# A change to a kernel

A Trainium2 kernel in raw Bass. Each change is traced through the code before it is run; then its result is given, and at the end why.

## The inputs

From the reference program:

~~~python
kernel_name = 'mk_adaln_d2_jaxref_r8_ace0a3'
~~~

The reference program's inputs, by name, type and shape:

~~~text
L0_attn_x: float32 [1, 1024, 512]
L0_attn_A_log: float32 [512, 16]
L0_attn_D: float32 [512]
L0_attn_x_proj_w: float32 [48, 512]
L0_attn_dt_proj_w: float32 [512, 16]
L0_attn_dt_proj_b: float32 [512]
L0_ffn_base_W: float32 [512, 512]
L0_ffn_base_b: float32 [512]
L0_ffn_router_W: float32 [15, 512]
L0_ffn_router_b: float32 [15]
L0_ffn_A: float32 [8, 16, 512]
L0_ffn_B: float32 [8, 512, 16]
L0_ffn_expert_map: int32 [15]
L0_c: float32 [1, 512]
L0_wmod: float32 [512, 3072]
L1_attn_w_attn: float32 [512, 1536]
L1_attn_b_attn: float32 [1536]
L1_attn_w_proj: float32 [512, 512]
L1_attn_b_proj: float32 [512]
L1_ffn_w_gate: float32 [1376, 512]
L1_ffn_w_up: float32 [1376, 512]
L1_ffn_w_down: float32 [512, 1376]
L1_c: float32 [1, 512]
L1_wmod: float32 [512, 3072]
~~~

## The kernel

This version passes the check below. Parts that the changes do not touch are left out, as marked.

~~~python
import math
from contextlib import ExitStack
import numpy as np
import concourse.bass as bass
from concourse import mybir
SQRT_HALF = 0.5 ** 0.5
P = 128
T, D = 1024, 512
NT, DC = T // P, D // P
HALF = 512
NS, RANK = 16, 16
E, R, NR = 8, 16, 15
NH, HD = 32, 16
GH = 4
NG = NH // GH
INTER = 1376
IC = (INTER + P - 1) // P
EPS = 1e-5
QK_ORDER = ((0, 0), (4, 0), (1, 0), (5, 0), (0, 1), (4, 1), (1, 1), (5, 1),
            (2, 0), (6, 0), (3, 0), (7, 0), (2, 1), (6, 1), (3, 1), (7, 1))
S_QK = 11
QK_FIRST = 2
LEAD = 12
MAGIC = 12582912.0
LOW = -3e38
ATT_K = 96
ATT_R = 3
ATT_A = 24
ATT_S = ATT_K + ATT_A
ATT_ALL = ATT_S + ATT_R
PARTS_Q = (0, 0, 1, 1, 0, 2)
PARTS_K = (0, 1, 0, 1, 2, 0)
# ... lines 33 to 36 left out
ALU = mybir.AluOpType
ACT = mybir.ActivationFunctionType
AX = mybir.AxisListType.X
UNITS = (
    ((0, 0, 512, 0),),
    ((1, 128, 384, 0), (3, 384, 128, 384)),
    ((0, 512, 512, 0),),
    ((2, 256, 256, 0), (6, 768, 256, 256)),
    ((1, 512, 512, 0),),
    ((2, 512, 512, 0),),
    ((3, 512, 512, 0),),
    ((4, 512, 512, 0),),
    ((5, 640, 384, 0), (7, 896, 128, 384)),
)
NU = len(UNITS)
FU = NU * GH
U_A = 3
SUNITS = tuple(u for i in range(NT) for u in
               [(None, i, kb) for kb in range(i // 4 * 4, i + 1)] + [(j, i, 0) for j in range(GH) if i >= 4])
SU = len(SUNITS)
assert SU == FU
S_ALL = NG * SU
S_PRO = SU + LEAD
T_AT = 4
S_RING, S_POS, T_POS = [], [], []
for n_ in range(S_ALL + 1):
    if (n_ % SU == T_AT and n_ > SU) or n_ == S_ALL:
        T_POS.append(len(S_RING))
        S_RING.append(("T", len(T_POS) - 1))
    if n_ < S_ALL:
        S_POS.append(len(S_RING))
        S_RING.append(("S", n_))
C_BANK, B_BANK, DA_BANK = 4, 5, 6
def program(nc, a, out):
    ctx = ExitStack()
    with ctx:
        KB = 1024
        base = 16512
        def at(name, kb, shape, dt=F32, off=0):
            return nc.alloc_sbuf_tensor_at(name, shape, dt, offset=base + int(kb * KB) + off)
        x_tok = at("x_tok", 0, [P, NT, D])
        xn = at("xn", 16, [P, 2, D])
# ... lines 79 to 82 left out
        def tiny(name, shape, dt=F32):
            n = int(np.prod(shape[1:])) * (2 if dt == BF16 else 4)
            t = nc.alloc_sbuf_tensor_at(name, shape, dt, offset=base + small[0])
            small[0] += (n + 31) // 32 * 32
            assert small[0] <= 30 * KB
            return t
        identf = tiny("identf", [P, P])
        identb = tiny("identb", [P, P], BF16)
        sel = tiny("sel", [96, 2 * NS], BF16)
        ones = tiny("ones", [P, P])
# ... lines 93 to 108 left out
        F_AT, H_AT, WP_AT, G_AT = 32, 80, 96, 104
# ... lines 110 to 112 left out
        OT = at("OT", F_AT + 43, [P, T])
        hT = at("hT", H_AT, [P, DC, T])
        AO = at("AO", H_AT, [P, NT, D])
# ... lines 116 to 124 left out
        RG = G_AT + 72
# ... lines 126 to 148 left out
        emapi = at("emapi", RG + 23, [P, NR], I32)
        emapf = at("emapf", RG + 23, [P, NR], F32, off=64)
        rb = at("rb", RG + 23, [P, NR], F32, off=128)
        rsum8 = at("rsum8", RG + 23, [P, 4, NT], F32, off=256)
        hw = at("hw", G_AT + 40, [P, NT, P])
        hwT = at("hwT", G_AT + 44, [P, T])
        yst = at("yst", G_AT + 48, [P, 2, D])
        bbc = at("bbc", G_AT + 52, [P, D])
        qkf = at("qkf", G_AT + 40, [P, 2, HALF])
        qkp = at("qkp", G_AT + 44, [P, 3, 3, HALF], BF16)
        vbc = at("vbc", 16, [P, D])
        V = at("V", G_AT + 70, [P, NT, NH, 32])
        prob = at("prob", G_AT, [P, 4, GH, HALF])
        stack = [at("stack0", G_AT + 54, [P, 2, GH, T], BF16), at("stack1", F_AT + 22, [P, 2, GH, T], BF16),
                 at("stack2", G_AT + 32, [P, 2, GH, T], BF16)]
        negm = at("negm", G_AT + 102, [P, P], BF16)
        mrow = at("mrow", 30, [P, NT, GH, NT])
        rr = at("rr", 31, [P, GH * NT])
        rd = at("rd", 31, [GH * NT, P], off=128)
        r3 = at("r3", G_AT + 53, [GH * NT, 3, P], BF16)
        rec = at("rec", 31, [P, 2, 4, GH], off=640)
        AOT = at("AOT", G_AT + 54, [P, DC, T])
        bpc = at("bpc", 18, [P, D])
        f_e = at("f_e", G_AT, [P, 2, HALF])
        f_r = at("f_r", G_AT + 4, [P, 2, HALF])
        f_y = at("f_y", G_AT + 8, [P, 2, HALF])
        f_s = at("f_s", G_AT + 12, [P, 2, HALF])
        f_a = at("f_a", G_AT + 16, [P, 2, HALF])
        f_m = at("f_m", G_AT + 20, [P, 2, HALF])
        wd = at("wd", G_AT + 24, [P, IC, D])
        inter = at("inter", G_AT + 46, [P, IC, T], BF16)
        wdp = at("wdp", G_AT + 68, [P, 3, IC, D], BF16)
        ps = ctx.enter_context(nc.psum_tensor("ps", [P, 8, HALF], F32))
        parts_dram = nc.dram_tensor("parts_dram", (3, 2 * D, T), BF16, kind="Internal").ap()
        sems = {}
        def sem(name):
            if name not in sems:
                sems[name] = ctx.enter_context(nc.semaphore(name))
            return sems[name]
        for n in ("in_c in_x0 in_x1 in_wb in_w1 in_id in_misc in_l0 in_lf in_attn in_proj in_gate in_up in_down wd_p0 wd_p1 wd_p2 wd_r0 wd_r1 in_att "
                  "c_exp c_silu mod_prod mod_add mod_mm mod_done mod_ev mod_ga mod_c1 mod_r1 negA setup "
                  "ln_ve ln_rstd ln_norm ln_tr ln_hT "
                  "xp_mm xp_in xp_bc dt_mm sp_rd sp_e sp_w sp_ln sp_z sp_u sp_w1 sp_g sp_cl sp_pu dg "
                  "b_mm c_mm c_evac b_evac da_done dbx_done dbx3_done scan_done st_done hc_done sum_done y_done ym yt "
                  "x0 ar_mm r_soft r_exp hw_done hw_tr hw_evac f0_mm f0_y x1 x1pre bias0 "
                  "qk_mm qk_evac qk_split v_mm v_done "
                  "s_mm m_done r_part rec_done r_rdy rt_mm rt_evac st_mm exp_done pv_done ot_evac ot_tr ao_done v_ones "
                  "aot_tr aot_evac pj_mm pj_y x2 x2pre bias1 "
                  "g_mm f_exp f_sgn f_y0 f_out dn_mm dn_y0 dn_sgn dn_y dn_done out_dma dchain pchain achain").split():
            sem(n)
        in_wa = [sem(f"in_wa{k}") for k in range(DC)]
        qk_wr = [sem(f"qk_wr{i}") for i in range(3)]
        stk = [sem(f"stk{i}") for i in range(3)]
        rrow = [sem(f"rrow{i}") for i in range(3)]
        S = sems
        block = ctx.enter_context(nc.Block())
        def half(h):
            return slice(h * HALF, (h + 1) * HALF)
        def tile(t):
            return slice(t * P, (t + 1) * P)
        def s_steps(t, k):
            early = 16 - S_QK
            return early + (S_PRO - early) * (t * DC + k + 1) // (NT * DC)
        def qk_bank(i):
            return i if i < 4 else 4 + i % 4
        def ln_bank(l, h):
            return 4 * (1 - h) if l == 0 else 4 * h
        def pj_bank(t):
            return (0, 1, 2, 6, 4, 5, 7, 6)[t]
        N_ALL = 2 * NS
        def dbx_count(n, c):
            return n * DC + c + 1 if n < NS else NS * DC + (n - NS) * (DC - 1) + c + 1
        def prep_act(n):
            return range(3 * (n - 1), min(3 * n, 7 * DC)) if 1 <= n < NS else range(0)
        PREP = ((0, 0), (0, 1), (1, 0), (2, 0), (3, 0), (0, 2), (1, 1), (2, 1), (3, 1), (0, 3), (1, 2), (2, 2), (3, 2),
                (1, 3), (2, 3), (3, 3))
        CLAMP = {5: 0, 6: 1, 9: 2, 12: 3}
        def prep_pool(n):
            return PREP[16 * (n - 4) // 12:16 * (n - 3) // 12] if 4 <= n < NS else ()
        def prod_act(n):
            return range(3 * (n - NS - 1), min(3 * (n - NS), 6 * DC)) if n > NS else range(0)
        def M_of(i):
            return min(P, INTER - (i % IC) * P)
        @block.sync
        def _(sp):
            def load(dst, src, s):
                sp.dma_start(dst, src).then_inc(s, 16)
# ... lines 236 to 266 left out
            def load_rows(s):
                for j in range(GH):
                    load(stack[s][ATT_K:ATT_S, 0, j, :].bitcast(U16), a["qconst"], S["in_att"])
                    load(stack[s][ATT_S:ATT_ALL, 1, j, :].bitcast(U16), a["kones"], S["in_att"])
# ... lines 271 to 275 left out
            def load_stack(g, pairs=(0, 1)):
                for a_ in pairs:
                    pair = slice(2 * a_, 2 * a_ + 2)
                    for o, order in ((0, PARTS_Q), (1, PARTS_K)):
                        for b, part in enumerate(order):
                            at_ = o * D + (g * GH + a_ * 2) * HD
                            load(stack[g % 3][16 * b:16 * b + 16, o, pair, :],
                                 parts_dram[part, at_:at_ + 2 * HD, :].rearrange("(h d) t -> d h t", d=HD), stk[g % 3])
                    load(stack[g % 3][ATT_K:ATT_S, 1, pair, :].bitcast(U16),
                         a["alibi"][g * GH + 2 * a_:g * GH + 2 * a_ + 2, :, :].rearrange("h r t -> r h t"), stk[g % 3])
# ... lines 286 to 295 left out
            for i in range(3):
                sp.wait_ge(qk_wr[i], 16 * 3 * len(range(i, 16, 3)))
            def load_shift(g):
                sp.wait_ge(S["rt_evac"], g + 1)
                for r in range(3):
                    load(stack[g % 3][ATT_S + r:ATT_S + r + 1, 0, :, :]
                         .rearrange("o h (i c) -> o (h i) c", c=P), r3[:, r, :], rrow[g % 3])
# ... lines 303 to 306 left out
            for g in range(NG):
                if g + 1 < NG:
                    load_shift(g + 1)
                sp.wait_ge(S["st_mm"], FU * (g + 1))
                if g + 3 < NG:
                    load_stack(g + 3)
            load(wu[:], a["wu"].rearrange("(k p) n -> p k n", p=P), S["in_up"])
            sp.wait_ge(S["pv_done"], NG * NU)
            sp.wait_ge(S["ao_done"], 2 * NG)
            load(wd[:, 0:IC - 1, :], a["wd"][0:(IC - 1) * P, :].rearrange("(k p) n -> p k n", p=P), S["in_down"])
            load(wd[0:INTER - (IC - 1) * P, IC - 1, :], a["wd"][(IC - 1) * P:INTER, :], S["in_down"])
            for t in range(NT):
                sp.wait_ge(S["dn_done"], t + 1)
                sp.dma_start(out[tile(t), :], x_tok[:, t, :]).then_inc(S["out_dma"], 16)
            sp.wait_ge(S["out_dma"], 16 * NT)
        @block.gpsimd
        def _(pool):
            n = [0]
            def link(ins):
                n[0] += 1
                ins.then_inc(S["pchain"], 1)
                pool.wait_ge(S["pchain"], n[0])
            pool.memset(ones[:], 1.0).then_inc(S["setup"], 1)
            link(pool.memset(mhalf[:], -0.5))
            def ln_rstd(l, h):
                pool.wait_ge(S["ln_ve"], 2 * l + h + 1)
                pool.tensor_tensor(rstd[:, 4 * h:4 * h + 4], veps[:, 4 * h:4 * h + 4], mhalf[:, 0:4], ALU.pow) \
                    .then_inc(S["ln_rstd"], 1)
            def pre_add(l, s, row):
                for t in range(NT):
                    pool.wait_ge(S["ln_norm"], NT * l + t + 1)
                    pool.tensor_tensor(x_tok[:, t, :], x_tok[:, t, :], row, ALU.add).then_inc(S[s], 1)
            ln_rstd(0, 0)
            ln_rstd(0, 1)
            def mod_sum(dst, src):
                pool.dma_start(wmod[:, dst, :], wmod[:, src, :], accum_op=ALU.add, max_dma_last_dim=1536) \
                    .then_inc(S["mod_add"], 16)
            def prepare(step, c):
# ... lines 345 to 352 left out
                elif step == 2:
                    pool.wait_ge(S["pchain"], n[0])
                    pool.tensor_tensor(dt, dt, lg, ALU.add).then_inc(S["pchain"], 1)
                    n[0] += 1
                else:
                    pool.wait_ge(S["pchain"], n[0])
                    pool.tensor_tensor(uT[:, c, half(1)], dt, hT[:, c, half(1)], ALU.mult).then_inc(S["sp_pu"], 1)
            def driven(m):
                pool.wait_ge(S["b_evac"], m - NS + 1)
                pool.tensor_tensor(dB3[m % 2], uT[:, DC - 1, half(1)], B_sb[:], ALU.mult).then_inc(S["dbx3_done"], 1)
            for m in range(N_ALL):
# ... lines 364 to 378 left out
                for c in range(DC):
# ... lines 380 to 383 left out
                    pool.tensor_tensor(hC[:, c, :], hs[:, c, :], C_sb[:, m % 2, :], ALU.mult).then_inc(S["hc_done"], 1)
                    if c == 1 and NS <= m < N_ALL - 1:
                        driven(m + 1)
                    if c in (1, 3) and todo:
                        prepare(*todo.pop(0))
            ln_rstd(1, 0)
            ln_rstd(1, 1)
            pool.wait_ge(S["bias0"], 16 * 4 + 1)
            pre_add(1, "x1pre", bbc[:])
            ln_rstd(2, 0)
            ln_rstd(2, 1)
            pool.wait_ge(S["x1"], NT)
            pool.memset(V[:, :, :, HD:32], 1.0).then_inc(S["v_ones"], 1)
            pool.wait_ge(S["bias1"], 16 * 2 + 1)
            pre_add(2, "x2pre", bpc[:])
            ln_rstd(3, 0)
            ln_rstd(3, 1)
            for i in range(IC + 1):
                for part, k in ((0, i), (1, i - 1)):
                    if 0 <= k < IC:
                        M = M_of(k)
                        pool.wait_ge(S[f"wd_p{part}"], k + 1)
                        pool.tensor_tensor(wd[0:M, k, :], wd[0:M, k, :], wdp[0:M, part, k, :], ALU.subtract) \
                            .then_inc(S[f"wd_r{part}"], 1)
        @block.scalar
        def _(act):
            n = [0]
            def link(ins):
                n[0] += 1
                ins.then_inc(S["achain"], 1)
                act.wait_ge(S["achain"], n[0])
            A_ = act.activation
# ... lines 416 to 418 left out
            def ln_out(l, layer, jshift, jscale, halves=(0, 1)):
                for h in halves:
                    act.wait_ge(S["ln_tr"], NT * l + 4 * h + 4)
                    if h == 0:
                        act.wait_ge(S["mod_done"], layer + 1)
                    for c in range(DC):
                        A_(hT[:, c, half(h)], ps[:, ln_bank(l, h) + c, :], ACT.Identity,
                           scale=modc[:, layer, jscale, c:c + 1], bias=modc[:, layer, jshift, c:c + 1]) \
                            .then_inc(S["ln_hT"], 1)
# ... lines 428 to 432 left out
            def soft_ln(b):
                h, c = b // DC, b % DC
                act.wait_ge(S["sp_w"], b + 1)
                A_(sp_log[:, c, :], sp_w[:, c, :], ACT.Ln).then_inc(S["sp_ln"], 1)
# ... lines 437 to 486 left out
            def product(i):
                kk, j = i // 6, i % 6
                act.wait_ge(S["in_w1"], 16 * DC)
                A_(wmod[:, kk, j * D:(j + 1) * D], wmod[:, kk, j * D:(j + 1) * D], ACT.Identity,
                   scale=sc[:, 1, kk:kk + 1]).then_inc(S["mod_prod"], 1)
            def copy_b(m):
                act.wait_ge(S["b_mm"], m + 1)
                if m > NS:
                    act.wait_ge(S["dbx3_done"], m - NS)
                A_(B_sb[:], ps[:, B_BANK, :], ACT.Copy).then_inc(S["b_evac"], 1)
            def copy_c(m):
                act.wait_ge(S["c_mm"], m + 1)
                if m >= 2:
                    act.wait_ge(S["hc_done"], (m - 1) * DC)
                A_(C_sb[:, m % 2, :], ps[:, C_BANK, :], ACT.Copy).then_inc(S["c_evac"], 1)
            def keep_state(i):
                m, c = i // DC, i % DC
                act.wait_ge(S["scan_done"], i + 1)
                A_(state[:, c * NS + m:c * NS + m + 1], hs[:, c, HALF - 1:HALF], ACT.Copy).then_inc(S["st_done"], 1)
# ... lines 506 to 518 left out
            def y_out(h, c):
                act.wait_ge(S["sum_done"], (NS * h + NS - 1) * DC + c + 1)
                A_(dtT[:, c, half(h)], ps[:, c, :], ACT.Copy).then_inc(S["ym"], 1)
            for m in range(N_ALL):
# ... lines 523 to 526 left out
                for c in range(DC):
# ... lines 528 to 531 left out
                    if m == NS and c >= 2:
                        for t in (2 * c - 4, 2 * c - 3):
                            act.wait_ge(S["yt"], t + 1)
                            A_(x_tok[:, t, :], ps[:, t, :], ACT.Copy).then_inc(S["x0"], 1)
                    if c == 2 and NS <= m < N_ALL - 1:
                        copy_b(m + 1)
                    elif todo:
                        (prepare if m < NS else product)(todo.pop(0))
            for c in range(DC):
                y_out(1, c)
# ... lines 542 to 555 left out
            for i in range(16):
# ... lines 557 to 561 left out
                ob = QK_ORDER[i][0]
                A_(qkf[:, i % 2, :], ps[:, qk_bank(i), :], ACT.Identity, bias=bqk[:, ob:ob + 1],
                   scale=1.0 / HD if ob < DC else 1.0).then_inc(S["qk_evac"], 1)
            def evacuate(g, b):
                act.wait_ge(S["pv_done"], g * NU + (U_A + 1 if b == 0 else NU))
                if g:
                    act.wait_ge(S["ot_tr"], 2 * (g - 1) + b + 1)
                A_(OT[:, half(b)], ps[:, 6 + b, :], ACT.Copy).then_inc(S["ot_evac"], 1)
            for F in range(NG * FU):
                g, f = F // FU, F % FU
                u, j = F // GH, F % GH
                act.wait_ge(S["st_mm"], F + 1)
                if j == 0 and u >= 4:
                    act.wait_ge(S["pv_done"], u - 3)
                A_(prob[:, u % 4, j, :], ps[:, 3 + F % 3, :], ACT.Exp).then_inc(S["exp_done"], 1)
                if g and f == 4:
                    evacuate(g - 1, 1)
                if f == 20:
                    evacuate(g, 0)
            evacuate(NG - 1, 1)
            ln_out(3, 1, 3, 4, (0,))
            for i in range(2 * IC):
                if i == 1:
                    ln_out(3, 1, 3, 4, (1,))
                ib, s = i % IC, i % 2
                M = min(P, INTER - ib * P)
                for part in range(3):
                    k = i - part
                    if 0 <= k < IC:
                        if part == 0 and k == 0:
                            act.wait_ge(S["in_down"], 32)
                        if part:
                            act.wait_ge(S[f"wd_r{part - 1}"], k + 1)
# ... lines 595 to 611 left out
        def _(pe):
            mm = pe.matmul
            def ln_transpose(l, h):
                for t in range(4 * h, 4 * h + 4):
                    pe.wait_ge(S["ln_norm"], NT * l + t + 1)
                    for c in range(DC):
                        ins = pe.transpose(ps[:, ln_bank(l, h) + c, (t % 4) * P:(t % 4 + 1) * P],
                                           xn[:, t % 2, c * P:(c + 1) * P], identf[:])
                    ins.then_inc(S["ln_tr"], 1)
            def mod_cols(cols, bank):
                for j in cols:
                    for c in range(DC):
                        ins = mm(ps[:, bank, j * DC + c:j * DC + c + 1], wmod[:, 0, j * D + c * P:j * D + (c + 1) * P],
                           ones[:, 0:1], start=True, stop=True)
                return ins
            def mod_rows(rows, bank):
                for r, j in enumerate(rows):
                    ins = mm(ps[:, bank + r, :], ones[:], wmod[:, 0, j * D:(j + 1) * D], start=True, stop=True)
                return ins
            def raw_cols(cols, bank):
                for j in cols:
                    for c in range(DC):
                        for kk in range(DC):
                            ins = mm(ps[:, bank, j * DC + c:j * DC + c + 1], wmod[:, kk, j * D + c * P:j * D + (c + 1) * P],
                                     sc[:, 0, kk:kk + 1], start=(kk == 0), stop=(kk == DC - 1))
                return ins
# ... lines 638 to 646 left out
            def x_proj(h):
                pe.wait_ge(S["ln_hT"], 4 * h + 4)
                for kk in range(DC):
                    ins = mm(ps[0:64, 4 * (1 - h), :], xpw[:, kk, :], hT[:, kk, half(h)],
                             start=(kk == 0), stop=(kk == DC - 1))
                ins.then_inc(S["xp_mm"], 1)
            def dt_proj(h, c):
                mm(ps[:, 4 * (1 - h) + c, :], dtw[:, c * P:(c + 1) * P], dtin[:], start=True, stop=True) \
                    .then_inc(S["dt_mm"], 1)
# ... lines 656 to 672 left out
            def broadcast(m):
# ... lines 674 to 679 left out
                else:
                    pe.wait_ge(S["dbx_done"], dbx_count(m - 1, DC - 1 if m <= NS else DC - 2))
                    if m > NS:
                        pe.wait_ge(S["b_evac"], m - NS)
                mm(ps[:, B_BANK, :], sel[:, s:s + 1].to_broadcast([96, P]), BCs[:, half(h)],
                   start=True, stop=True).then_inc(S["b_mm"], 1)
                if m:
                    pe.wait_ge(S["c_evac"], m)
                mm(ps[:, C_BANK, :], sel[:, s + NS:s + NS + 1].to_broadcast([96, P]), BCs[:, half(h)],
                   start=True, stop=True).then_inc(S["c_mm"], 1)
            def y_start(h, c):
                if h:
                    pe.wait_ge(S["x0"], c + 1)
                mm(ps[:, c, :], dgD[:, c, :], hT[:, c, half(h)], start=True, stop=False, skip_group_check=True)
# ... lines 694 to 698 left out
            for m in range(N_ALL):
                h, s = m // NS, m % NS
                for c in range(DC):
# ... lines 702 to 704 left out
                    mm(ps[:, c, :], identf[:], hC[:, c, :], start=False, stop=(s == NS - 1),
                       skip_group_check=True).then_inc(S["sum_done"], 1)
                if m == NS - 1:
                    pe.wait_ge(S["dg"], 2 * DC)
                    def turn(t, blocks):
                        for c in blocks:
                            ins = mm(ps[:, t, c * P:(c + 1) * P], dtT[:, c, tile(t)], dgA[:, c, :], start=False,
                                     stop=(c == DC - 1), skip_group_check=True)
                        return ins
                    def x_in(t):
                        mm(ps[:, t, :], identf[:], x_tok[:, t, :], start=True, stop=False, skip_group_check=True)
# ... lines 716 to 752 left out
            def base_out(t):
                for k in range(DC):
                    mm(ps[:, 4 + t % 4, :], hT[:, k, tile(t)], wbase[:, k, :], start=(k == 0), stop=False)
            def lora_out(t):
                mm(ps[:, 4 + t % 4, :], hwT[:, tile(t)], wlb[:], start=False, stop=True).then_inc(S["f0_mm"], 1)
            for t in range(4):
                base_out(t)
# ... lines 760 to 770 left out
            def ring_free(pos):
                if pos >= 3:
                    what, k = S_RING[pos - 3]
                    if what == "S":
                        pe.wait_ge(S["m_done"], k + 1)
                    else:
                        pe.wait_ge(S["rt_evac"], k + 1)
            def shift_transpose(g):
                ring_free(T_POS[g])
                pe.wait_ge(S["r_rdy"], g + 1)
                pe.transpose(ps[0:GH * NT, T_POS[g] % 3, 0:P], rr[:], identf[:]).then_inc(S["rt_mm"], 1)
            def scores(n):
                g, (j, i, kb) = n // SU, SUNITS[n % SU]
                if n % SU == T_AT and g:
                    shift_transpose(g - 1)
                if n % SU == 0:
                    pe.wait_ge(stk[g % 3], 16 * 26 * (g // 3 + 1))
                    if g == 2:
                        pe.wait_ge(S["in_att"], 16 * (1 + 3 * 2 * GH))
                ring_free(S_POS[n])
                bank = S_POS[n] % 3
                qk = stack[g % 3]
                if j is None:
                    for j_ in range(GH):
                        ins = mm(ps[:, bank, tile(j_)], qk[0:ATT_S, 0, j_, tile(i)], qk[0:ATT_S, 1, j_, tile(kb)],
                                 start=True, stop=kb < i)
                        if kb == i:
                            ins = mm(ps[:, bank, tile(j_)], negm[:], identb[:], start=False, stop=True)
                else:
                    ins = mm(ps[:, bank, :], qk[0:ATT_S, 0, j, tile(i)], qk[0:ATT_S, 1, j, 0:HALF], start=True, stop=True)
                ins.then_inc(S["s_mm"], 1)
            def transposed_scores(F):
                g, u, j = F // FU, F // GH % NU, F % GH
                if F % FU == 0:
                    pe.wait_ge(rrow[g % 3], 16 * 3 * (g // 3 + 1))
                if F >= 3:
                    pe.wait_ge(S["exp_done"], F - 2)
                bank = 3 + F % 3
                qk = stack[g % 3]
                for kb, q0, w, col in UNITS[u]:
                    diag = q0 == kb * P
                    ins = mm(ps[:, bank, col:col + w], qk[0:ATT_ALL, 1, j, tile(kb)], qk[0:ATT_ALL, 0, j, q0:q0 + w],
                             start=True, stop=not diag)
                    if diag:
                        ins = mm(ps[:, bank, col:col + P], identb[:], negm[:], start=False, stop=True)
                ins.then_inc(S["st_mm"], 1)
            def weighted_values(U, piece):
                g, u = U // NU, U % NU
                if piece == 0:
                    if u == 0 and g:
                        pe.wait_ge(S["ao_done"], 2 * g - 1)
                    if u == 2 and g:
                        pe.wait_ge(S["ao_done"], 2 * g)
                    pe.wait_ge(S["exp_done"], GH * (U + 1))
                kb, q0, w, col = UNITS[u][piece]
                b = q0 // HALF
                for j in range(GH):
                    ins = mm(ps[32 * j:32 * j + 32, 6 + b, q0 % HALF:q0 % HALF + w],
                             V[:, kb, g * GH + j, :], prob[:, U % 4, j, col:col + w],
                             start=(kb == 0), stop=(u == NU - 1 or (u == U_A and b == 0)), skip_group_check=True)
                if piece == len(UNITS[u]) - 1:
                    ins.then_inc(S["pv_done"], 1)
            def back(g, b):
                pe.wait_ge(S["ot_evac"], 2 * g + b + 1)
                for t in range(4):
                    ins = pe.transpose(ps[:, 6 + b, tile(t)], OT[:, (4 * b + t) * P:(4 * b + t + 1) * P], identf[:])
                ins.then_inc(S["ot_tr"], 1)
            pe.wait_ge(S["mod_done"], 2)
            ln_transpose(2, 0)
            pe.wait_ge(S["in_attn"], 16)
            n = 0
            for i, (ob, h) in enumerate(QK_ORDER):
                if i == QK_FIRST:
                    pe.wait_ge(S["f0_y"], NT)
                    ln_transpose(2, 1)
                pe.wait_ge(S["ln_hT"], 20 + 4 * h)
                if i >= 8:
                    pe.wait_ge(S["qk_evac"], i - 3)
                for k in range(DC):
                    ins = mm(ps[:, qk_bank(i), :], wattn[:, k, ob * P:(ob + 1) * P], hT[:, k, half(h)],
                             start=(k == 0), stop=(k == DC - 1))
                ins.then_inc(S["qk_mm"], 1)
                if i >= S_QK:
                    if n == 0:
                        pe.wait_ge(S["in_att"], 16 * (1 + 2 * 2 * GH))
                    scores(n)
                    n += 1
            for t in range(NT):
                if t < 4:
                    pe.wait_ge(S["qk_evac"], 13 + t)
                else:
                    pe.wait_ge(S["v_done"], t - 3)
                for k in range(DC):
                    ins = mm(ps[:, 4 + t % 4, :], hT[:, k, tile(t)], wattn[:, k, 2 * D:3 * D],
                             start=(k == 0), stop=(k == DC - 1))
                    if k == DC - 1:
                        ins.then_inc(S["v_mm"], 1)
                    while n < s_steps(t, k):
                        scores(n)
                        n += 1
            pe.wait_ge(S["v_done"], NT)
            pe.wait_ge(S["v_ones"], 1)
            AO_SETS = ((0, 0), (0, 1), (0, 2), (1, 0), (1, 1), (1, 2), (0, 3), (1, 3))
            def turn(n, bank):
                h, c = AO_SETS[n]
                for t in range(4 * h, 4 * h + 4):
                    ins = pe.transpose(ps[:, bank, tile(t % 4)], AO[:, t, c * P:(c + 1) * P], identf[:])
                ins.then_inc(S["aot_tr"], 1)
            def project(t, k):
                pe.wait_ge(S["aot_evac"], AO_SETS.index((t // 4, k)) + 1)
                ins = mm(ps[:, pj_bank(t), :], AOT[:, k, tile(t)], wproj[:, k, :], start=(k == 0), stop=(k == DC - 1),
                         skip_group_check=True)
                if k == DC - 1:
                    ins.then_inc(S["pj_mm"], 1)
            def last_group(f):
                if f == 2:
                    pe.wait_ge(S["m_done"], S_ALL)
                    pe.wait_ge(S["rt_evac"], NG)
                    pe.wait_ge(S["ao_done"], 2 * (NG - 2))
                if 2 <= f < 5:
                    turn(f - 2, f - 2)
                if 6 <= f < 9:
                    pe.wait_ge(S["aot_evac"], f - 5)
                    turn(f - 3, f - 6)
                if f == 11:
                    pe.wait_ge(S["in_proj"], 16)
                if 11 <= f < 20:
                    t, k = (f - 11) // 3, (f - 11) % 3
                    if k == 0:
                        pe.wait_ge(S["aot_evac"], 4 + t)
                    project(t, k)
                if f == 22:
                    back(NG - 1, 0)
                if f == 25:
                    pe.wait_ge(S["ao_done"], 2 * NG - 1)
                    turn(6, 6)
                if 28 <= f < 31:
                    project(f - 28, 3)
                if 31 <= f < 35:
                    project(3, f - 31)
            for F in range(NG * FU):
                g, f = F // FU, F % FU
                U, j = F // GH - 1, F % GH
                if F + S_PRO < S_ALL:
                    scores(F + S_PRO)
                if F + S_PRO == S_ALL + T_AT:
                    shift_transpose(NG - 1)
                transposed_scores(F)
                if U >= 0 and 0 <= j - 2 < len(UNITS[U % NU]):
                    weighted_values(U, j - 2)
                if g and f == 8:
                    back(g - 1, 1)
                if f == 24 and g < NG - 1:
                    back(g, 0)
                if g == NG - 1:
                    last_group(f)
            for piece in range(len(UNITS[NU - 1])):
                weighted_values(NG * NU - 1, piece)
            for k in range(3):
                project(4, k)
            back(NG - 1, 1)
            for k in range(3):
                project(5, k)
            pe.wait_ge(S["ao_done"], 2 * NG)
            turn(7, 3)
            project(4, 3)
            project(5, 3)
            ln_transpose(3, 0)
            for k in range(DC):
                project(6, k)
            pe.wait_ge(S["pj_y"], 4)
            for k in range(DC):
                project(7, k)
            pe.wait_ge(S["in_gate"], 16)
            pe.wait_ge(S["in_up"], 16)
            for i in range(2 * IC):
                if i == 1:
                    pe.wait_ge(S["pj_y"], NT)
                    ln_transpose(3, 1)
                h, ib, s = i // IC, i % IC, i % 2
                M = M_of(i)
# ... lines 952 to 954 left out
                for b, w in ((0, wg), (1, wu)):
                    for k in range(DC):
                        ins = mm(ps[0:M, 2 * s + b, :], w[:, k, ib * P:ib * P + M], hT[:, k, half(h)],
                                 start=(k == 0), stop=(k == DC - 1))
                ins.then_inc(S["g_mm"], 1)
            pe.wait_ge(S["wd_p2"], IC)
            for t in range(NT):
# ... lines 962 to 964 left out
                for k in range(IC):
                    M = M_of(k)
                    for part in range(3):
                        ins = mm(ps[:, 4 + t % 4, :], inter[0:M, k, tile(t)], wdp[0:M, part, k, :],
                                 start=(k == 0 and part == 0), stop=(k == IC - 1 and part == 2))
                ins.then_inc(S["dn_mm"], 1)
        @block.vector
        def _(v):
            n = [0]
            def link(ins):
                n[0] += 1
                ins.then_inc(S["dchain"], 1)
                v.wait_ge(S["dchain"], n[0])
            ts, tt, stt = v.tensor_scalar, v.tensor_tensor, v.scalar_tensor_tensor
            def ln_stats(tiles):
                for t in tiles:
                    v.bn_stats(stats[:, t, :], x_tok[:, t, :]).then_inc(S["dchain"], 1)
                    n[0] += 1
            def ln_var(h):
                v.wait_ge(S["dchain"], n[0])
                for t in range(4 * h, 4 * h + 4):
                    v.bn_aggr(mv[:, t, :], stats[:, t, :]).then_inc(S["dchain"], 1)
                    n[0] += 1
                v.wait_ge(S["dchain"], n[0])
                ts(veps[:, 4 * h:4 * h + 4], mv[:, 4 * h:4 * h + 4, 1], EPS, None, ALU.add).then_inc(S["ln_ve"], 1)
            def ln_norm(l, h, part=(0, 4)):
                v.wait_ge(S["ln_rstd"], 2 * l + h + 1)
                for t in range(4 * h + part[0], 4 * h + part[1]):
                    if not (l == 0 and t < 2):
                        v.wait_ge(S["ln_tr"], NT * l + t - 1)
                    ts(xn[:, t % 2, :], x_tok[:, t, :], mv[:, t, 0:1], rstd[:, t:t + 1], ALU.subtract, ALU.mult) \
                        .then_inc(S["ln_norm"], 1)
            def gate(dst, src, tmp):
                link(ts(tmp, src, 0.0, 2.0, ALU.is_ge, ALU.mult))
                link(stt(dst, tmp, 1.0, src, ALU.subtract, ALU.mult))
                link(ts(dst, dst, 0.25, None, ALU.max))
                link(stt(dst, tmp, 1.0, dst, ALU.subtract, ALU.mult))
# ... lines 1002 to 1015 left out
            link(v.tensor_copy(modc[:, 0, 0:2, :], ps[:, 0, 0:8].rearrange("p (j c) -> p j c", c=DC)))
            ts(modc[:, 0, 1, :], modc[:, 0, 1, :], 1.0, None, ALU.add).then_inc(S["mod_done"], 1)
            ln_norm(0, 1, (2, 4))
            def dt_in(h):
                v.wait_ge(S["xp_mm"], h + 1)
                bank = 4 * (1 - h)
                v.tensor_copy(dtin[:], ps[0:RANK, bank, :]).then_inc(S["xp_in"], 1)
                v.tensor_copy(bcf[:, half(h)], ps[32:64, bank, :]).then_inc(S["xp_in"], 1)
                v.wait_ge(S["xp_in"], 2 * h + 2)
            def split_bc(h):
                b, m_ = bcf[:, half(h)], mid[:, half(h)]
                link(v.tensor_copy(BCs[0:32, half(h)], b))
                link(tt(b, b, BCs[0:32, half(h)], ALU.subtract))
                link(v.tensor_copy(m_, b))
                link(v.tensor_copy(BCs[32:64, half(h)], m_))
                link(tt(b, b, m_, ALU.subtract))
                v.tensor_copy(BCs[64:96, half(h)], b).then_inc(S["xp_bc"], 1)
            dt_in(0)
            v.wait_ge(S["negA"], 1)
            v.wait_ge(S["in_misc"], 16 * 6)
            ts(bqk[:, 0:4], bqk[:, 0:4], 1.0 / HD, None, ALU.mult).then_inc(S["negA"], 1)
            ts(nA[:], nA[:], -1.0, None, ALU.mult).then_inc(S["negA"], 1)
            split_bc(0)
            dt_in(1)
            def chain(ins):
                n[0] += 1
                ins.then_inc(S["dchain"], 1)
                return n[0]
            def excess(b):
                v.wait_ge(S["sp_w"], b + 1)
                v.wait_ge(S["sp_ln"], b + 1)
                return chain(stt(sp_log[:, b, :], sp_w[:, b, :], 1.0, sp_log[:, b, :], ALU.subtract, ALU.subtract))
# ... lines 1048 to 1067 left out
            gate(modc[:, 0, 2, :], modt[:, 0, :], modt[:, 1, :])
            ts(modc[:, 0, 4, :], modc[:, 0, 4, :], 1.0, None, ALU.add).then_inc(S["mod_ga"], 1)
            def driven(m, c):
                h = m // NS
# ... lines 1072 to 1084 left out
            for m in range(N_ALL):
                h, s = m // NS, m % NS
                mine = DC if h == 0 else DC - 1
                for c in range(DC):
# ... lines 1089 to 1103 left out
                    v.tensor_tensor_scan(hs[:, c, :], ps[:, DA_BANK + c % 2, :],
                                         dBx[:, c, :] if c < mine else dB3[m % 2], init,
                                         ALU.mult, ALU.add).then_inc(S["scan_done"], 1)
                    if c == 2 and m in CLAMP:
                        cl = CLAMP[m]
                        v.wait_ge(S["sp_g"], cl + 1)
                        stt(sp_log[:, cl, :], sp_log[:, cl, :], 0.0, uT[:, cl, half(1)], ALU.max, ALU.min)                             .then_inc(S["sp_cl"], 1)
            for t in range(4):
                v.wait_ge(S["x0"], t + 1)
                ln_stats((t,))
            ln_var(0)
            for t in range(4):
                v.wait_ge(S["yt"], 4 + t + 1)
                tt(x_tok[:, 4 + t, :], x_tok[:, 4 + t, :], ps[:, 4 + t, :], ALU.add).then_inc(S["x0"], 1)
            for t in range(4, NT):
                v.wait_ge(S["x0"], t + 1)
# ... lines 1120 to 1125 left out
            link(ts(modc[:, 1, 4, :], modc[:, 1, 4, :], 1.0, 1.0 / 128.0, ALU.add, ALU.mult))
            ts(modc[:, 1, 3, :], modc[:, 1, 3, :], 1.0 / 128.0, None, ALU.mult).then_inc(S["mod_done"], 1)
            gate(gb0[:], gb0[:], wrk[:])
            v.wait_ge(S["bias0"], 16 * 4)
# ... lines 1130 to 1145 left out
            for t in range(NT):
                v.max(top[:, t, :], prb[:, t, :]).then_inc(S["dchain"], 1)
                n[0] += 1
            for t in range(NT):
# ... lines 1150 to 1167 left out
            ins.then_inc(S["hw_done"], 1)
            def gated(mmsem, ysem, xsem, presem, bank, g, start=0, end=NT):
                for t in range(start, end + 2):
                    if t < end:
                        v.wait_ge(S[mmsem], t + 1)
                        if t >= 2:
                            v.wait_ge(S[xsem], t - 1)
                        tt(yst[:, t % 2, :], ps[:, bank(t), :], g[:], ALU.mult).then_inc(S[ysem], 1)
                    if start + 1 <= t <= end:
                        v.wait_ge(S[ysem], t)
                        v.wait_ge(S[presem], t)
                        tt(x_tok[:, t - 1, :], x_tok[:, t - 1, :], yst[:, (t - 1) % 2, :], ALU.add) \
                            .then_inc(S[xsem], 1)
                    if t >= start + 2:
# ... lines 1182 to 1186 left out
            ln_norm(2, 0)
            v.wait_ge(S["mod_r1"], 2)
            gate(ga1[:], ga1[:], wrk[:])
            gate(gb1[:], gb1[:], wrk[:])
            ln_norm(2, 1, (0, 2))
            link(v.memset(mrow[:], LOW))
            def value(t):
                v.wait_ge(S["v_mm"], t + 1)
                tt(V[:, t, :, 0:HD], ps[:, 4 + t % 4, :].rearrange("p (h d) -> p h d", d=HD),
                   vbc[:].rearrange("p (h d) -> p h d", d=HD), ALU.add).then_inc(S["v_done"], 1)
            def maximum(n):
                j, i, kb = SUNITS[n % SU]
                bank = S_POS[n] % 3
                if n % SU == 0 and n:
                    v.wait_ge(S["r_rdy"], n // SU)
                v.wait_ge(S["s_mm"], n + 1)
                if j is None:
                    v.reduce_max(mrow[:, kb, :, i], ps[:, bank, :].rearrange("p (j c) -> p j c", c=P), AX) \
                        .then_inc(S["m_done"], 1)
                else:
                    v.reduce_max(mrow[:, 0, j, i:i + 1], ps[:, bank, :], AX).then_inc(S["m_done"], 1)
                g = n // SU
                if n % SU == SU - 1:
                    v.wait_ge(S["m_done"], n + 1)
                    if g:
                        v.wait_ge(S["rt_mm"], g)
                    v.tensor_reduce(rr[:], mrow[:].rearrange("p k j i -> p (j i) k"), AX, ALU.max, negate=True) \
                        .then_inc(S["r_rdy"], 1)
                if g and n % SU == T_AT - 1:
                    split_shift(g - 1)
            def split_shift(g):
                v.wait_ge(S["rt_mm"], g + 1)
                if g:
                    v.wait_ge(rrow[(g - 1) % 3], 16 * 3 * ((g - 1) // 3 + 1))
                pr = ps[0:GH * NT, T_POS[g] % 3, 0:P]
                v.tensor_copy(r3[:, 0, :], pr).then_inc(S["r_part"], 1)
                v.wait_ge(S["r_part"], g * 3 + 1)
                tt(rd[:], pr, r3[:, 0, :], ALU.subtract).then_inc(S["r_part"], 1)
                v.wait_ge(S["r_part"], g * 3 + 2)
                v.tensor_copy(r3[:, 1, :], rd[:]).then_inc(S["r_part"], 1)
                v.wait_ge(S["r_part"], g * 3 + 3)
                tt(r3[:, 2, :], rd[:], r3[:, 1, :], ALU.subtract).then_inc(S["rt_evac"], 1)
            def turned(n, bank):
                h, c = ((0, 0), (0, 1), (0, 2), (1, 0), (1, 1), (1, 2), (0, 3), (1, 3))[n]
                v.wait_ge(S["aot_tr"], n + 1)
                v.tensor_copy(AOT[:, c, half(h)], ps[:, bank, :]).then_inc(S["aot_evac"], 1)
            def normalise(g, b):
                v.wait_ge(S["ot_tr"], g * 2 + (b + 1))
                o = ps[:, 6 + b, :].rearrange("p (t j d) -> p t j d", t=4, d=32)
                v.reciprocal(rec[:, b, :, :], o[:, :, :, HD]).then_inc(S["rec_done"], 1)
                v.wait_ge(S["rec_done"], g * 2 + (b + 1))
                tt(AO[:, 4 * b:4 * b + 4, g * (GH * HD):(g + 1) * (GH * HD)].rearrange("p t (j d) -> p t j d", d=HD),
                   o[:, :, :, 0:HD], rec[:, b, :, :].unsqueeze(3).to_broadcast([P, 4, GH, HD]), ALU.mult) \
                    .then_inc(S["ao_done"], 1)
            n_ = 0
            for i in range(16):
# ... lines 1243 to 1252 left out
                if i >= S_QK:
                    maximum(n_)
                    n_ += 1
            v.wait_ge(S["bias1"], 32)
            tt(bpc[:], bpc[:], ga1[:], ALU.mult).then_inc(S["bias1"], 1)
            for t in range(NT):
                while n_ < s_steps(t, 0):
                    maximum(n_)
                    n_ += 1
                if t:
                    value(t - 1)
            while n_ < S_PRO:
                maximum(n_)
                n_ += 1
            value(NT - 1)
            for F in range(NG * FU):
                g, f = F // FU, F % FU
                if F + S_PRO < S_ALL:
                    maximum(F + S_PRO)
                if F + S_PRO == S_ALL + T_AT:
                    split_shift(NG - 1)
                if g and f == 11:
                    normalise(g - 1, 1)
                if f == 27 and g < NG - 1:
                    normalise(g, 0)
                if F == FU * (NG - 1) + 8:
                    for n_ in range(6):
                        turned(n_, n_ % 3)
            normalise(NG - 1, 0)
            turned(6, 6)
            gated("pj_mm", "pj_y", "x2", "x2pre", pj_bank, ga1, 0, NT // 2)
            normalise(NG - 1, 1)
            turned(7, 3)
            ln_norm(3, 0)
            gated("pj_mm", "pj_y", "x2", "x2pre", pj_bank, ga1, NT // 2, NT)
            ln_norm(3, 1)
            def trunc(y, s, M, sgn_sem, sgn_count, dst):
                link(ts(f_a[0:M, s, :].bitcast(I32), y.bitcast(I32), 0x7FFFFFFF, None, ALU.bitwise_and))
                link(ts(f_m[0:M, s, :], f_a[0:M, s, :], MAGIC, None, ALU.add))
                link(stt(f_a[0:M, s, :], f_m[0:M, s, :], MAGIC, f_a[0:M, s, :], ALU.subtract, ALU.subtract))
                link(stt(f_m[0:M, s, :], f_a[0:M, s, :], 0.0, f_m[0:M, s, :], ALU.is_gt, ALU.subtract))
                v.wait_ge(sgn_sem, sgn_count)
                return stt(dst, f_m[0:M, s, :], MAGIC, f_s[0:M, s, :], ALU.add, ALU.mult)
            for i in range(2 * IC):
                h, ib, s = i // IC, i % IC, i % 2
                M = M_of(i)
# ... lines 1299 to 1302 left out
                link(tt(f_y[0:M, s, :], f_r[0:M, s, :], ps[0:M, 2 * s + 1, :], ALU.mult))
                ts(f_y[0:M, s, :], f_y[0:M, s, :], -128.0, 127.0, ALU.max, ALU.min).then_inc(S["f_y0"], 1)
                v.wait_ge(S["f_y0"], i + 1)
                trunc(f_y[0:M, s, :], s, M, S["f_sgn"], i + 1, inter[0:M, ib, half(h)]).then_inc(S["f_out"], 1)
            for t in range(NT):
                s = t % 2
                v.wait_ge(S["dn_mm"], t + 1)
                link(ts(f_y[:, s, :], ps[:, 4 + t % 4, :], -128.0, -128.0, ALU.mult, ALU.max))
                ts(f_y[:, s, :], f_y[:, s, :], 127.0, None, ALU.min).then_inc(S["dn_y0"], 1)
                v.wait_ge(S["dn_y0"], t + 1)
                link(trunc(f_y[:, s, :], s, P, S["dn_sgn"], t + 1, f_r[:, s, :]))
# ... lines 1314 to 1316 left out
def bf16_bits(x):
    b = np.ascontiguousarray(x, dtype=np.float32).view(np.uint32)
    return ((b + 0x7FFF + ((b >> 16) & 1)) >> 16).astype(np.uint16)
def bf16_value(b):
    return (b.astype(np.uint32) << 16).view(np.float32)
def alibi_slopes():
    cp2 = 2 ** math.floor(math.log2(NH))
    b = 2 ** (-2 ** (-(math.log2(cp2) - 3)))
    return (b ** np.arange(1, cp2 + 1, dtype=np.float32)).astype(np.float32)
def constants():
    def three(x):
        h = bf16_bits(x)
        m = bf16_bits(x - bf16_value(h))
        return h, m, bf16_bits(x - bf16_value(h) - bf16_value(m))
# ... lines 1331 to 1339 left out
    return {
        "ident": np.eye(P, dtype=np.float32), "identb": bf16_bits(np.eye(P)),
        "sel": bf16_bits(np.tile(np.eye(2 * NS), (3, 1))),
        "negm": bf16_bits(np.where(p[:, None] > p[None, :], -1e38, 0.0)),
        "qconst": bf16_bits(qconst), "kones": bf16_bits(np.ones((ATT_R, T))), "alibi": alibi,
        "eidx": np.tile(np.arange(E, dtype=np.float32)[None, :, None], (P, 1, NR)),
    }
def kernel(**inp):
# ... lines 1348 to 1357 left out
    arrays = dict(
# ... lines 1359 to 1362 left out
        D=cols(g["L0_attn_D"]), dt_b=cols(g["L0_attn_dt_proj_b"]),
# ... lines 1364 to 1374 left out
    aps = {k: nc.dram_tensor(f"in_{k}", x.shape, mybir.dt.from_np(x.dtype), kind="ExternalInput").ap()
           for k, x in arrays.items()}
    out = nc.dram_tensor("out_x", (T, D), F32, kind="ExternalOutput").ap()
# ... lines 1378 to 1381 left out
~~~

## The check

Each version is built for the chip and then run in the instruction-level simulator with its race detector on. The run must end, and the outputs must be finite and agree with the reference within bounds. A version can fail by a data race, a semaphore race, a deadlock, NaN or inf, wrong values, a read of memory that it has not written, or a refusal by the build. The simulator fills memory that was never written with NaN and refuses most reads of bytes that still belong to an earlier tile.

## Change 1, to the kernel above

~~~diff
--- before.py
+++ after.py
@@ -51,6 +51,9 @@
 NU = len(UNITS)
 FU = NU * GH
 U_A = 3
+MASKS = tuple(sum(q0 == kb * P for kb, q0, w, col in unit) for unit in UNITS)
+M_ALL = sum(MASKS)
+PV_LAG = 2
 SUNITS = tuple(u for i in range(NT) for u in
                [(None, i, kb) for kb in range(i // 4 * 4, i + 1)] + [(j, i, 0) for j in range(GH) if i >= 4])
 SU = len(SUNITS)
@@ -192,7 +195,7 @@
                   "b_mm c_mm c_evac b_evac da_done dbx_done dbx3_done scan_done st_done hc_done sum_done y_done ym yt "
                   "x0 ar_mm r_soft r_exp hw_done hw_tr hw_evac f0_mm f0_y x1 x1pre bias0 "
                   "qk_mm qk_evac qk_split v_mm v_done "
-                  "s_mm m_done r_part rec_done r_rdy rt_mm rt_evac st_mm exp_done pv_done ot_evac ot_tr ao_done v_ones "
+                  "s_mm m_done r_part rec_done r_rdy rt_mm rt_evac st_mm exp_done masked pv_done ot_evac ot_tr ao_done v_ones "
                   "aot_tr aot_evac pj_mm pj_y x2 x2pre bias1 "
                   "g_mm f_exp f_sgn f_y0 f_out dn_mm dn_y0 dn_sgn dn_y dn_done out_dma dchain pchain achain").split():
             sem(n)
@@ -396,6 +399,15 @@
             pool.memset(V[:, :, :, HD:32], 1.0).then_inc(S["v_ones"], 1)
             pool.wait_ge(S["bias1"], 16 * 2 + 1)
             pre_add(2, "x2pre", bpc[:])
+            zero = pool.to_reg(0.0)
+            for U in range(NG * NU):
+                if MASKS[U % NU]:
+                    pool.wait_ge(S["exp_done"], GH * (U + 1))
+                for kb, q0, w, col in UNITS[U % NU]:
+                    if q0 == kb * P:
+                        triangle = prob[:, U % 4, :, col:col + P]
+                        pool.affine_select(triangle, triangle, [[0, GH], [1, P]], ALU.is_ge, zero,
+                                           base=0, channel_multiplier=-1).then_inc(S["masked"], 1)
             ln_rstd(3, 0)
             ln_rstd(3, 1)
             for i in range(IC + 1):
@@ -574,9 +586,9 @@
                 if j == 0 and u >= 4:
                     act.wait_ge(S["pv_done"], u - 3)
                 A_(prob[:, u % 4, j, :], ps[:, 3 + F % 3, :], ACT.Exp).then_inc(S["exp_done"], 1)
-                if g and f == 4:
+                if g and f == 8:
                     evacuate(g - 1, 1)
-                if f == 20:
+                if f == 24:
                     evacuate(g, 0)
             evacuate(NG - 1, 1)
             ln_out(3, 1, 3, 4, (0,))
@@ -808,11 +820,8 @@
                 bank = 3 + F % 3
                 qk = stack[g % 3]
                 for kb, q0, w, col in UNITS[u]:
-                    diag = q0 == kb * P
                     ins = mm(ps[:, bank, col:col + w], qk[0:ATT_ALL, 1, j, tile(kb)], qk[0:ATT_ALL, 0, j, q0:q0 + w],
-                             start=True, stop=not diag)
-                    if diag:
-                        ins = mm(ps[:, bank, col:col + P], identb[:], negm[:], start=False, stop=True)
+                             start=True, stop=True)
                 ins.then_inc(S["st_mm"], 1)
             def weighted_values(U, piece):
                 g, u = U // NU, U % NU
@@ -821,7 +830,7 @@
                         pe.wait_ge(S["ao_done"], 2 * g - 1)
                     if u == 2 and g:
                         pe.wait_ge(S["ao_done"], 2 * g)
-                    pe.wait_ge(S["exp_done"], GH * (U + 1))
+                    pe.wait_ge(S["masked" if MASKS[u] else "exp_done"], (U // NU * M_ALL + sum(MASKS[0:u + 1])) if MASKS[u] else GH * (U + 1))
                 kb, q0, w, col = UNITS[u][piece]
                 b = q0 // HALF
                 for j in range(GH):
@@ -899,18 +908,19 @@
                     if k == 0:
                         pe.wait_ge(S["aot_evac"], 4 + t)
                     project(t, k)
-                if f == 22:
+                if f == 26:
                     back(NG - 1, 0)
-                if f == 25:
+                if f == 29:
                     pe.wait_ge(S["ao_done"], 2 * NG - 1)
                     turn(6, 6)
-                if 28 <= f < 31:
-                    project(f - 28, 3)
-                if 31 <= f < 35:
-                    project(3, f - 31)
+                if 32 <= f < 35:
+                    project(f - 32, 3)
+                if f == 35:
+                    for k in range(DC):
+                        project(3, k)
             for F in range(NG * FU):
                 g, f = F // FU, F % FU
-                U, j = F // GH - 1, F % GH
+                U, j = F // GH - PV_LAG, F % GH
                 if F + S_PRO < S_ALL:
                     scores(F + S_PRO)
                 if F + S_PRO == S_ALL + T_AT:
@@ -918,14 +928,15 @@
                 transposed_scores(F)
                 if U >= 0 and 0 <= j - 2 < len(UNITS[U % NU]):
                     weighted_values(U, j - 2)
-                if g and f == 8:
+                if g and f == 12:
                     back(g - 1, 1)
-                if f == 24 and g < NG - 1:
+                if f == 28 and g < NG - 1:
                     back(g, 0)
                 if g == NG - 1:
                     last_group(f)
-            for piece in range(len(UNITS[NU - 1])):
-                weighted_values(NG * NU - 1, piece)
+            for U in range(NG * NU - PV_LAG, NG * NU):
+                for piece in range(len(UNITS[U % NU])):
+                    weighted_values(U, piece)
             for k in range(3):
                 project(4, k)
             back(NG - 1, 1)
@@ -1271,9 +1282,9 @@
                     maximum(F + S_PRO)
                 if F + S_PRO == S_ALL + T_AT:
                     split_shift(NG - 1)
-                if g and f == 11:
+                if g and f == 15:
                     normalise(g - 1, 1)
-                if f == 27 and g < NG - 1:
+                if f == 31 and g < NG - 1:
                     normalise(g, 0)
                 if F == FU * (NG - 1) + 8:
                     for n_ in range(6):
~~~

### Trace

1. Hunks in order.
 - Constants: adds `MASKS`, `M_ALL`, `PV_LAG = 2`.
 - Names: adds semaphore `masked`.
 - Pool: after `pre_add(2, ...)`, adds a loop of `affine_select` over `prob[:, U % 4, :, col:col + P]`.
 - ACT: `evacuate` moves from f 4/20 to 8/24.
 - PE `transposed_scores`: removes the `negm` matmul on banks 3 to 5.
 - PE `weighted_values`: waits on `masked` for units with a diagonal.
 - PE `last_group`: `back` 22→26, `turn(6, 6)` 25→29, the last projections to 32..35.
 - PE main loop: U lags by 2, `back` moves to 12/28, and the tail covers two units.
 - DVE: `normalise` moves to 15/31.

2. Constants. NG = 32/4 = 8, NU = 9, FU = 36. SUNITS holds 20 + 16 = 36, so S_PRO = 48 and S_ALL = 288. The diagonals per unit are (1,2,0,2,0,0,0,1,2), so M_ALL = 8. Unit 1 is (1,128) and (3,384), both diagonal. Unit 2 is (0,512), not diagonal. The final `masked` total is 64.

3. Do the counts meet the Pool increments? Unit 0 waits 1, unit 1 waits 3, unit 3 waits 5, unit 7 waits 6, unit 8 waits 8. In group 3, unit 3 waits 24 + 5 = 29. For U = 71 the wait is 56 + 8 = 64. Pool increments once per diagonal piece in that same order, and only PE waits on the semaphore. Counts agree.

4. Mask polarity. `prob` has keys on partitions and queries on columns. The value is column minus partition, kept where it is at least 0, so query ≥ key stays. `negm` penalised `p[:, None] > p[None, :]`, the same triangle. Pattern `[[0, GH], [1, P]]` matches the [P, 4, 128] view. Operand and result are fp32 in SBUF, which Pool may access; PSUM is not touched. `zero` comes from `to_reg(0.0)`; nothing printed contradicts that form.

5. Pool ordering. Each masked unit waits `exp_done >= GH * (U + 1)`, so all four heads are written. The two selects in unit 1 cover columns 0..127 and 384..511, which are disjoint. The Trainium skill warns of a GPSIMD instruction reading partitions that another core wrote in the instruction before; each select is in place per partition and the bytes differ. PE starts only after the completion increments.

6. Can ACT overwrite a slot still being masked? At F = 4u, ACT waits `pv_done >= u - 3`, so unit u-4 has been multiplied. That unit waited for `masked`, so Pool is behind it too. For U = 4 in slot 0, `pv_done` 1 follows `masked` 1. The rewrite is ordered.

7. Does the lag lock up? PE issues unit U at F = 4(U+2)+2 and +3. Exp at F = 4u needs unit u-4, issued at F = 4u-6 or 4u-5. PE does not need that exp until `transposed_scores(4u + 3)`, or, in the last group, until `back(NG - 1, 0)` at f = 26 for the exp at f = 24. First: exp 16 needs unit 0, issued at F = 10. Middle: exp 144 needs unit 32, at 138. Last: exp 284 needs unit 67, at 278. No cycle. Pool passes `pre_add(2, ...)` on `ln_norm` and `bias1`, both produced before DVE's F loop.

8. Handover of banks 6 and 7. A group's last unit is issued at F = 36g+6 and 36g+7, ACT evacuates after exp f = 8, and PE `back(g - 1, 1)` comes at f = 12. DVE normalises after its maximum at f = 15, whose scores PE issues at f = 15. The next bank-7 write is unit 2 at f = 18 and waits `ao_done >= 2 * g`. Unit 0 at f = 10 waits 2g-1, met by `normalise(g-1,0)` placed at f = 31 of the previous group. Half 0 finishes at f = 23, is evacuated at 24 and turned at 28. These pairs are ordered.

9. Last group, g = 7. Unit 66 ends at f = 23, `evacuate(7, 0)` waits `pv_done` 67, and `back(7, 0)` is at f = 26. `turn(6, 6)` at 29 waits `ao_done` 15; DVE supplies it after its loop, where its last score reduction was at F = 239. `project(t, 3)` at 32..34 waits `aot_evac` 7. `project(3, k)` at f = 35 opens with a wait of only 1. Is bank 6 free? The preceding `project(2, 3)` on PE already waited for 7, which follows `turned(6, 6)`, so it is free.

10. Tail. F = 287 gives U = 69, so the tail runs 70 and 71. Unit 71 waits `masked` 64, which follows `exp_done` 288, so ACT's reads of banks 3..5 precede `project(4, k)` in bank 4 and `turn(7, 3)`. `wd` over `prob` still waits `pv_done` 72.

11. The removed block did more than zero the result: it made Exp's input about -1e38. What does Exp now see above the diagonal? The shift row subtracts the row maximum, while `scores` still applies `negm` when finding it. The shift therefore covers only keys up to the query. A later key has no bound from it.

12. Magnitude. `alibi_slopes` with NH = 32 has cp2 = 32 and b = 2^(-2^-2) = 0.841, so head 0 has slope 0.841. The left-out part of `constants` hides the bias rows, so their sign is not printed. Under the usual causal form, slope × (key - query), a query at column 0 and key at partition 127 get 0.841 × 127 = 106.8 above the diagonal key. Exp in fp32 overflows above about 88.7. Head 1 (0.707 × 127 = 89.8) is borderline; later heads stay below, apart from the qk difference.

13. Does anything clamp first? `A_(prob[:, u % 4, j, :], ps[:, 3 + F % 3, :], ACT.Exp)` reads PSUM directly. The very first exp (g = 0, unit 0, j = 0) covers query block 0 against key block 0, so it would write +inf in the corner. `affine_select` then replaces exactly that triangle by 0, and a select need not carry the inf to PV. The outputs may therefore be finite, but an inf would stand in `prob` on the way. The Trainium skill does not say how such an intermediate value is treated in simulation.

14. Weighing. Synchronisation, counts, banks and mask geometry close. The exposed point is Exp on unmasked scores: with the steepest slope and the usual sign, overflow occurs in the first unit of group 0, before any Pool instruction can erase it. This depends on the hidden bias sign and on intermediate infs being caught. The forecast is a non-finite value on the way, narrowly ahead of a pass; if it passes, the line that saves it is the select that overwrites the triangle before `masked` releases PE.

Verdict before the run: it produces NaN or inf (chance of passing: 48 in 100).

### Result

The version produced NaN or inf.

~~~text
NonfiniteError: dt.float32@ps_set+1536:[[4096, 128], [1, 512]]_acted has 237 nonfinite elements, 0.36163330078125%
~~~

## Trying a fix

Steps 11 to 13 found it. `ps_set+1536` over 128 by 512 is bank 3, which head 0 of unit 0 reads first; 237 of 65536 is the printed 0.3616%. A constant taken from every query's shift keeps Exp finite and cancels in `normalise`.

~~~diff
--- before.py
+++ after.py
@@ -1231,7 +1231,7 @@
                     v.wait_ge(rrow[(g - 1) % 3], 16 * 3 * ((g - 1) // 3 + 1))
                 pr = ps[0:GH * NT, T_POS[g] % 3, 0:P]
-                v.tensor_copy(r3[:, 0, :], pr).then_inc(S["r_part"], 1)
+                ts(r3[:, 0, :], pr, 40.0, None, ALU.subtract).then_inc(S["r_part"], 1)
                 v.wait_ge(S["r_part"], g * 3 + 1)
-                tt(rd[:], pr, r3[:, 0, :], ALU.subtract).then_inc(S["r_part"], 1)
+                stt(rd[:], pr, 40.0, r3[:, 0, :], ALU.subtract, ALU.subtract).then_inc(S["r_part"], 1)
                 v.wait_ge(S["r_part"], g * 3 + 2)
                 v.tensor_copy(r3[:, 1, :], rd[:]).then_inc(S["r_part"], 1)
~~~

The steepest masked argument falls from about 107 to about 67, leaving some 21 for differences of the products. The causal maximum becomes exp(-40), a normal fp32 value, and the ones column of `V` carries the same factor. No count or wait changes. The risks are slightly coarser rounding before Exp, which later truncation could amplify, and a fault in the Pool or lag schedule that the early stop hid. Both look smaller than the chance of a pass. Chance of passing: 82 in 100.

The patched version passed the check.

The pass confirms that lowering each shift by 40 keeps Exp finite in the tested case and cancels in `normalise` within bounds; the patched version was not run on a chip. It cures the overflow and keeps the Pool masking. The fall to about 67 is an estimate that rests on left-out bias rows. It gives up some rounding accuracy and a bound that holds for any input, which masking before Exp would give.

## Why change 1 failed

The rule comes from the message: the simulator refuses a nonfinite activation result, even one that a later instruction would overwrite. `affine_select` comes after Exp and is too late for that. Before change 1, the `negm` matmul protected these lines by making every later key's score about -1e38 in PSUM.

The failing kernel might still give finite outputs on a chip, if the select discards the inf, so harm there is unclear.

The trace in hindsight. The forecast was right. Steps 11 to 13 decided it.

Step 6 is false in "That unit waited for `masked`". Units 2, 4, 5 and 6 have `MASKS` 0 and wait on `exp_done`; Pool skips them, so the ordering still holds. Step 8's "DVE normalises after its maximum at f = 15" fails for g = 7, since maxima stop at F = 239 and that trip is F = 267; nothing depends on it.

Step 12 guessed the bias sign, which lies in left-out lines; the number of nonfinite elements supports it. The first result settles step 13's doubt: an intermediate inf is caught. The patched version keeps the Pool masking and the lag of two units, and its pass in the simulator bears out the counts of step 3, the mask polarity of step 4 and the absence of a lock-up in step 7.

To carry over. When a causal mask is moved from before Exp to after it, check whether the subtracted maximum covers the masked entries, and bound their excess (here slope times distance plus the difference of the query-key products) against about 88.7.
